# A change to a kernel

A Trainium2 kernel in raw Bass. Each change is traced through the code before it is run; then its result is given, and at the end why.

## The inputs

The reference program's inputs, by name, type and shape:

~~~text
x: float32 [3125, 256]
src: int32 [53125]
dst: int32 [53125]
L0_gnn_ln1_w: float32 [256]
L0_gnn_ln1_b: float32 [256]
L0_gnn_ln2_w: float32 [256]
L0_gnn_ln2_b: float32 [256]
L0_gnn_wq: float32 [256, 256]
L0_gnn_bq: float32 [256]
L0_gnn_wk: float32 [256, 256]
L0_gnn_bk: float32 [256]
L0_gnn_wv: float32 [256, 256]
L0_gnn_bv: float32 [256]
L0_gnn_wskip: float32 [256, 256]
L0_gnn_bskip: float32 [256]
L0_gnn_w1: float32 [256, 512]
L0_gnn_b1: float32 [512]
L0_gnn_w2: float32 [512, 256]
L0_gnn_b2: float32 [256]
L0_ffn_Wr: float32 [256, 8]
L0_ffn_br: float32 [8]
L0_ffn_W1: float32 [8, 256, 512]
L0_ffn_b1: float32 [8, 512]
L0_ffn_W2: float32 [8, 512, 256]
L0_ffn_b2: float32 [8, 256]
L0_ffn_gamma: float32 [256]
L0_ffn_beta: float32 [256]
L1_gnn_W1: float32 [256, 256]
L1_gnn_b1: float32 [256]
L1_gnn_W2: float32 [256, 256]
L1_gnn_b2: float32 [256]
L1_gnn_a: float32 [1]
L1_ffn_Wr: float32 [256, 8]
L1_ffn_br: float32 [8]
L1_ffn_ln_g: float32 [8, 256]
L1_ffn_ln_b: float32 [8, 256]
L1_ffn_W1: float32 [8, 256, 1024]
L1_ffn_b1: float32 [8, 1024]
L1_ffn_W2: float32 [8, 1024, 256]
L1_ffn_b2: float32 [8, 256]
~~~

## The kernel

This version passes the check below. Parts that the changes do not touch are left out, as marked.

~~~python
from contextlib import ExitStack
import math
import concourse.bass as bass
from concourse import mybir
F32 = mybir.dt.float32
F16 = mybir.dt.float16
BF16 = mybir.dt.bfloat16
I32 = mybir.dt.int32
ALU = mybir.AluOpType
ACT = mybir.ActivationFunctionType
AX = mybir.AxisListType.X
P = 128
N = 3125
D = 256
KD = D // P
E = 53125
HEADS = 4
C = D // HEADS
NT = (N + P - 1) // P
TAIL = N - (NT - 1) * P
EC = (E + P - 1) // P
RING = 8
ET = ((E + NT * (P - 1)) // P + RING) // RING * RING
EXPERTS = 8
EPS = 1e-5
FAR = 1e30
GT = 5
GROUPS = NT // GT
GW = GT * P
BT = 256
BATCHES = (2 * N + EXPERTS * (BT - 1)) // BT
# ... lines 32 to 37 stand in the diff
def flat(ap):
    return ap.rearrange("p o d -> p (o d)")
class Scope:
    def __init__(self, nc, ctx, tag):
        self.nc, self.ctx, self.tag = nc, ctx, tag
        self.sems = []
# ... lines 44 to 48 left out
    def sb(self, name, shape, dt=F32):
        return self.ctx.enter_context(self.nc.sbuf_tensor(f"{name}_{self.tag}", shape, dt))
    def ps(self, name, shape, dt=F32):
        return self.ctx.enter_context(self.nc.psum_tensor(f"{name}_{self.tag}", shape, dt))
    def sem(self, name):
        self.sems.append(self.nc.alloc_semaphore(f"{name}_{self.tag}"))
        return self.sems[-1]
def chained(dve, sem):
    step = [0]
    def then(ins):
        step[0] += 1
        ins.then_inc(sem, 1)
        dve.wait_ge(sem, step[0])
    return then
def row(dram, n=D):
    return dram.rearrange("(o d) -> o d", o=1).to_broadcast([P, n])
# ... lines 65 to 71 stand in the diff
        filled = Scope(nc, inner, "const").sem("filled")
        block = inner.enter_context(nc.Block())
        @block.gpsimd
        def _(pool):
# ... lines 76 to 81 stand in the diff
            pool.wait_ge(filled, 2)
            nc.gpsimd.affine_select(out=c["below"][:, :], in_=c["ones"][:, :], compare_op=ALU.is_gt, fill=0.0, base=0,
                                    pattern=[[1, P]], channel_multiplier=-1)
            nc.gpsimd.affine_select(out=c["real"][:, :], in_=c["ones"][:, :], compare_op=ALU.is_gt, fill=0.0, base=TAIL,
                                    pattern=[[0, P]], channel_multiplier=-1)
            for name, ones in (("ident", "ones"), ("ident_b", "ones_b")):
# ... lines 88 to 92 left out
        sc = Scope(nc, ctx, "load")
        cleared, loaded = sc.sem("cleared"), sc.sem("loaded")
        block = ctx.enter_context(nc.Block())
        @block.vector
        def _(dve):
            nc.vector.memset(X[:, NT - 1, :], 0.0).then_inc(cleared, 1)
        @block.sync
        def _(sp):
            sp.dma_start(X[:, 0:NT - 1, :], x[0:(NT - 1) * P, :].rearrange("(b p) d -> p b d", p=P)).then_inc(loaded, 16)
            sp.wait_ge(cleared, 1)
            sp.dma_start(X[0:TAIL, NT - 1, :], x[(NT - 1) * P:N, :]).then_inc(loaded, 16)
            sp.wait_ge(loaded, 32)
def sort_edges(nc, tag, key, other, consts, local_of, other_of, bucket_of, cleared=None):
    with ExitStack() as ctx:
        sc = Scope(nc, ctx, tag)
        key_i = sc.sb("key_i", [P, EC], I32)
# ... lines 109 to 115 stand in the diff
        count = sc.sb("count", [P, NT])
        upto = sc.sb("upto", [P, NT])
        ti = sc.sb("ti", [P, NT], I32)
        tf = sc.sb("tf", [P, NT])
        first = sc.sb("first", [P, NT])
        offset = sc.sb("offset", [P, NT])
# ... lines 122 to 143 stand in the diff
            sp.wait_ge(padded, 2)
            for dram, tile in ((key, key_i), (other, oth_i)):
                sp.dma_start(tile[0:full, :], dram[0:full * EC].rearrange("(p j) -> p j", j=EC)).then_inc(loaded, 16)
                sp.dma_start(tile[full:full + 1, 0:E - full * EC],
                             dram[full * EC:E].rearrange("(p j) -> p j", p=1)).then_inc(loaded, 16)
            if cleared is not None:
# ... lines 150 to 156 left out
        def _(pool):
            if cleared is not None:
                nc.gpsimd.memset(zeros[:, :], 0.0).then_inc(zeros_made, 1)
        @block.vector
        def _(dve):
            then = chained(dve, chain)
            nc.vector.memset(key_i[:, :], NT * P).then_inc(padded, 1)
            nc.vector.memset(oth_i[:, :], 0).then_inc(padded, 1)
            nc.vector.memset(zero[:, :], 0.0)
            nc.vector.memset(other_of[:, ET:ETX], 0)
# ... lines 167 to 182 stand in the diff
                                              member[:, :, :].rearrange("p b j -> p (b j)"),
                                              zero[:, 0:1].to_broadcast([P, NT * EC]), 0.0, ALU.add, ALU.add))
            then(nc.vector.tensor_copy(upto[:, :], running[:, :, EC - 1]))
# ... lines 186 to 198 stand in the diff
                                         offset[:, :, None].to_broadcast([P, NT, EC]), ALU.add))
            then(nc.vector.tensor_tensor(running[:, :, :], running[:, :, :], member[:, :, :], ALU.mult))
            then(nc.vector.tensor_reduce(pos_f[:, :], running[:, :, :].rearrange("p b j -> p j b"), AX, ALU.add))
            then(nc.vector.tensor_scalar(key_i[:, :], pos_f[:, :], -1.0, None, ALU.add))
            then(nc.vector.tensor_scalar(tmp_i[:, :], key_i[:, :], 7, None, ALU.arith_shift_right))
# ... lines 204 to 241 stand in the diff
def layer_norm(nc, tag, src, dst, gamma=None, beta=None, add_to=None):
    with ExitStack() as ctx:
        sc = Scope(nc, ctx, tag)
        stats = sc.sb("stats", [P, NT, 6])
        moments = sc.sb("moments", [P, NT, 2])
        rstd = sc.sb("rstd", [P, NT])
# ... lines 248 to 251 left out
        stats_done, aggregated, scaled = sc.sem("stats_done"), sc.sem("aggregated"), sc.sem("scaled")
        block = ctx.enter_context(nc.Block())
        @block.sync
        def _(sp):
            if gamma is not None:
                sp.dma_start(g_row[:, :], row(gamma)).then_inc(loaded, 16)
                sp.dma_start(b_row[:, :], row(beta)).then_inc(loaded, 16)
        @block.scalar
        def _(act):
            act.wait_ge(aggregated, NT + 1)
            nc.scalar.activation(rstd[:, :], moments[:, :, 1], ACT.Sqrt, bias=eps[:, 0:1]).then_inc(deviated, 1)
# ... lines 263 to 280 stand in the diff
                then(nc.vector.tensor_tensor(dst[:, :, :], dst[:, :, :], g_row[:, None, :].to_broadcast([P, NT, D]), ALU.mult))
                then(nc.vector.tensor_tensor(dst[:, :, :], dst[:, :, :], b_row[:, None, :].to_broadcast([P, NT, D]), ALU.add))
            if add_to is not None:
                then(nc.vector.tensor_tensor(add_to[:, :, :], add_to[:, :, :], dst[:, :, :], ALU.add))
def in_pairs(eng, body):
# ... lines 286 to 291 left out
        sc = Scope(nc, ctx, tag)
        r = sc.sb("r", [P, D])
        loaded, chain = sc.sem("loaded"), sc.sem("chain")
        block = ctx.enter_context(nc.Block())
        @block.sync
        def _(sp):
            if row_dram is not None:
                sp.dma_start(r[:, :], row(row_dram)).then_inc(loaded, 16)
        @block.vector
        def _(dve):
            if row_dram is not None:
                dve.wait_ge(loaded, 16)
            work(r, chained(dve, chain))
# ... lines 305 to 307 left out
def project(nc, tag, consts, source, weights, bias_rows, width, steps, handle, stores):
    with ExitStack() as ctx:
        sc = Scope(nc, ctx, tag)
# ... lines 311 to 319 left out
        block = ctx.enter_context(nc.Block())
        @block.sync
        def _(sp):
            for dram, c0 in weights:
                sp.dma_start(W[:, :, c0:c0 + dram.shape[1]], dram.rearrange("(k p) n -> p k n", p=P)).then_inc(loaded, 16)
            for dram, c0 in bias_rows:
                sp.dma_start(biases[:, c0:c0 + dram.shape[0]], row(dram, dram.shape[0])).then_inc(loaded, 16)
            if stores:
                sp.wait_ge(dve_handled, (NT + 2) * steps)
                for table, buf in stores:
                    sp.dma_start(table.rearrange("(b p) d -> p b d", p=P), buf[:, :, :]).then_inc(stored, 16)
                sp.wait_ge(stored, 16 * len(stores))
        @block.gpsimd
        def _(pool):
            def body(t0, n):
                for u in range(n):
                    pool.wait_ge(pe_turned, t0 * 2 + (u + 1) * 2)
                    nc.gpsimd.tensor_copy(placed[:, u, :], flat(source[:, at(t0 + u), :])).then_inc(pool_placed, 1)
            in_pairs(pool, body)
        @block.tensor
        def _(pe):
            nc.tensor.sem_inc(pe_turned, 4)
            nc.tensor.sem_inc(pe_projected, 2)
            pe.wait_ge(loaded, 16 * (len(weights) + len(bias_rows)))
            def body(t0, n):
                for u in range(n):
                    pe.wait_ge(pool_placed, t0 + (u + 1))
                    pe.wait_ge(act_turned, t0 + (u + 1))
                    for k in range(KD):
                        nc.tensor.transpose(ps_turn[u][:, k * P:(k + 1) * P], placed[:, u, k * P:(k + 1) * P],
                                            consts["ident"][:, :]).then_inc(pe_turned, 1)
                for u in range(n):
                    pe.wait_ge(act_turned, t0 + (u + 3))
                    pe.wait_ge(dve_handled, t0 * steps + (u + 1) * steps)
                    for c0 in range(0, width, 512):
                        w = min(512, width - c0)
                        for k in range(KD):
                            mm = nc.tensor.matmul(out[u][:, c0:c0 + w], turned[:, u, k * P:(k + 1) * P],
                                                  W[:, k, c0:c0 + w], start=(k == 0), stop=(k == KD - 1))
                    mm.then_inc(pe_projected, 1)
            in_pairs(pe, body)
        @block.scalar
        def _(act):
            nc.scalar.sem_inc(act_turned, 2)
            def body(t0, n):
                for u in range(n):
                    act.wait_ge(pe_turned, t0 * 2 + (u + 3) * 2)
                    act.wait_ge(pe_projected, t0 + (u + 1))
                    nc.scalar.activation(turned[:, u, :], ps_turn[u][:, :], ACT.Copy).then_inc(act_turned, 1)
            in_pairs(act, body)
        @block.vector
        def _(dve):
            nc.vector.sem_inc(dve_handled, 2 * steps)
# ... lines 373 to 376 left out
                    def then(ins):
                        made[0] += 1
                        ins.then_inc(dve_handled, 1)
# ... lines 380 to 383 left out
def turn_nodes(nc, tag, consts, source, dest):
    with ExitStack() as ctx:
        sc = Scope(nc, ctx, tag)
# ... lines 387 to 389 left out
        block = ctx.enter_context(nc.Block())
        @block.gpsimd
        def _(pool):
            def body(t0, n):
                for u in range(n):
                    pool.wait_ge(pe_turned, t0 * 2 + (u + 1) * 2)
                    nc.gpsimd.tensor_copy(placed[:, u, :], flat(source[:, at(t0 + u), :])).then_inc(pool_placed, 1)
            in_pairs(pool, body)
        @block.tensor
        def _(pe):
            nc.tensor.sem_inc(pe_turned, 4)
            def body(t0, n):
                for u in range(n):
                    pe.wait_ge(pool_placed, t0 + (u + 1))
                    pe.wait_ge(act_turned, t0 + (u + 1))
                    for k in range(KD):
                        nc.tensor.transpose(ps_turn[u][:, k * P:(k + 1) * P], placed[:, u, k * P:(k + 1) * P],
                                            consts["ident"][:, :]).then_inc(pe_turned, 1)
            in_pairs(pe, body)
        @block.scalar
        def _(act):
            nc.scalar.sem_inc(act_turned, 2)
            def body(t0, n):
                for u in range(n):
                    act.wait_ge(pe_turned, t0 * 2 + (u + 3) * 2)
                    nc.scalar.activation(dest[:, :, at((t0 + u) * P, P)], ps_turn[u][:, :].rearrange("p (k n) -> p k n", k=KD),
                                         ACT.Copy).then_inc(act_turned, 1)
            in_pairs(act, body)
# ... lines 418 to 421 left out
SLOTS = 4
LEAD = 4
# ... lines 424 to 429 left out
def done(eng, sem, i, s, lag=0):
# ... lines 431 to 445 left out
def attention_scores(nc, consts, k_table, Q3, edges, scores, most):
    local_of, other_of, bucket_of = edges
    with ExitStack() as ctx:
        sc = Scope(nc, ctx, "score")
# ... lines 450 to 462 left out
        indexed, begun, cleared = sc.sem("indexed"), sc.sem("begun"), sc.sem("cleared")
# ... lines 464 to 467 left out
        block = ctx.enter_context(nc.Block())
        @block.gpsimd
        def _(pool):
            gather_rows(nc, pool, k_table, rows, index, indexed, begun, gathered)
        @block.scalar
        def _(act):
# ... lines 474 to 477 left out
            def turn(i, s):
# ... lines 479 to 484 left out
                nc.scalar.activation(away[:, v, :, :].rearrange("p g e -> p (g e)"), ps_turn[u][:, :], ACT.Copy, bias=-FAR,
                                     scale=FAR).then_inc(act_away, 1)
# ... lines 487 to 505 left out
                    tr = nc.tensor.transpose(ps_turn[u][:, g * P:(g + 1) * P], onehot[:, u, g, :], consts["ident"][:, :])
# ... lines 507 to 616 left out
    local_of, other_of, bucket_of = edges
    with ExitStack() as ctx:
        sc = Scope(nc, ctx, "attend")
# ... lines 620 to 629 left out
        indexed, begun, cleared, each_added = sc.sem("indexed"), sc.sem("begun"), sc.sem("cleared"), sc.sem("each_added")
        dve_onehot, pe_turned, act_turned, pe_most = (sc.sem(s) for s in ("dve_onehot", "pe_turned", "act_turned", "pe_most"))
        dve_less, act_exp, dve_message, pe_summed = (sc.sem(s) for s in ("dve_less", "act_exp", "dve_message", "pe_summed"))
        block = ctx.enter_context(nc.Block())
        @block.gpsimd
        def _(pool):
            gather_rows(nc, pool, v_table, rows, index, indexed, begun, gathered)
# ... lines 637 to 760 left out
    local_of, other_of, bucket_of = edges
    with ExitStack() as ctx:
        sc = Scope(nc, ctx, tag)
# ... lines 764 to 768 left out
        indexed, begun, cleared, each_added = sc.sem("indexed"), sc.sem("begun"), sc.sem("cleared"), sc.sem("each_added")
        dve_onehot, pe_summed = sc.sem("dve_onehot"), sc.sem("pe_summed")
        block = ctx.enter_context(nc.Block())
        @block.gpsimd
        def _(pool):
            gather_rows(nc, pool, table, rows, index, indexed, begun, gathered)
        @block.scalar
        def _(act):
            for s in range(STEPS):
                copy_index(nc, index, other_of, s * STEP, s, indexed)
            with act.Fori(0, ET // RING) as i:
                for s in range(STEPS):
                    done(act, pe_summed, i, s)
                    copy_index(nc, index, other_of, i * RING + (s * STEP + RING), s, indexed)
# ... lines 783 to 816 left out
        sc = Scope(nc, ctx, "join")
        none = sc.sb("none", [P, NT, HEADS])
        chain = sc.sem("chain")
        block = ctx.enter_context(nc.Block())
        @block.vector
        def _(dve):
            then = chained(dve, chain)
            den = total[:, :, D:AW]
            then(nc.vector.tensor_scalar(none[:, :, :], den, 0.0, None, ALU.is_equal))
            then(nc.vector.tensor_tensor(none[:, :, :], none[:, :, :], den, ALU.add))
            then(nc.vector.reciprocal(none[:, :, :], none[:, :, :]))
            for h in range(HEADS):
                part = total[:, :, h * C:(h + 1) * C]
                then(nc.vector.tensor_tensor(part, part, none[:, :, h:h + 1].to_broadcast([P, NT, C]), ALU.mult))
            then(nc.vector.tensor_tensor(skip[:, :, :], skip[:, :, :], total[:, :, 0:D], ALU.add))
            then(nc.vector.tensor_tensor(X[:, :, :], X[:, :, :], skip[:, :, :], ALU.add))
def divide_by_count(nc, tag, total, table=None, bias=None, slope=None, residual=None, dest=None, add_to=None):
    with ExitStack() as ctx:
        sc = Scope(nc, ctx, tag)
# ... lines 836 to 841 left out
        block = ctx.enter_context(nc.Block())
        @block.sync
        def _(sp):
            if table is not None:
                sp.wait_ge(divided, 1)
                sp.dma_start(table.rearrange("(b p) d -> p b d", p=P), total[:, :, 0:D]).then_inc(stored, 16)
                sp.wait_ge(stored, 16)
            else:
                sp.dma_start(b_row[:, :], row(bias)).then_inc(loaded, 16)
                sp.dma_start(a[:, :], row(slope, 1)).then_inc(loaded, 16)
        @block.vector
        def _(dve):
            then = chained(dve, chain)
            count = total[:, :, D]
# ... lines 856 to 876 left out
def top_two(nc, sc, then, consts, probs, T):
    found = []
    left = probs
    for n in range(2):
        best = sc[f"best{n}"]
        first = sc[f"first{n}"]
# ... lines 883 to 903 left out
def softmax_steps(nc, dve, then, peak, sums, x, T, exp_asked, exp_done, n):
    shape = [P, T, x.shape[2]]
    then(nc.vector.tensor_reduce(peak[:, :], x[:, :, :], AX, ALU.max))
    nc.vector.tensor_tensor(x[:, :, :], x[:, :, :], peak[:, :, None].to_broadcast(shape), ALU.subtract).then_inc(exp_asked, 1)
# ... lines 908 to 911 left out
def route_all(nc, consts, U, Wr, br, chosen, gate):
    capacity = float(math.ceil(N * 1.25 / EXPERTS))
    with ExitStack() as ctx:
        sc = Scope(nc, ctx, "route")
# ... lines 916 to 925 left out
        total = sc.ps("total", [P, D])
        loaded, chain, summed = sc.sem("loaded"), sc.sem("chain"), sc.sem("summed")
        exp_asked, exp_done = sc.sem("exp_asked"), sc.sem("exp_done")
        block = ctx.enter_context(nc.Block())
        @block.sync
        def _(sp):
            sp.dma_start(wr[:, :, :].rearrange("p d e -> p (d e)"), row(Wr.rearrange("d e -> (d e)"), D * EXPERTS)).then_inc(loaded, 16)
            sp.dma_start(br_row[:, 0, :], row(br, EXPERTS)).then_inc(loaded, 16)
        @block.tensor
        def _(pe):
            nc.tensor.matmul(total[:, :], consts["real"][:, :], U[:, NT - 1, :], start=True, stop=False)
            for t in range(NT - 1):
                mm = nc.tensor.matmul(total[:, :], consts["ones"][:, :], U[:, t, :], start=False, stop=(t == NT - 2))
            mm.then_inc(summed, 1)
        @block.scalar
        def _(act):
            for n, x in enumerate((rw, rw, two)):
                act.wait_ge(exp_asked, n + 1)
                nc.scalar.activation(x[:, :, :], x[:, :, :], ACT.Exp).then_inc(exp_done, 1)
        @block.vector
        def _(dve):
            then = chained(dve, chain)
            dve.wait_ge(loaded, 32)
            dve.wait_ge(summed, 1)
# ... lines 950 to 966 left out
def route_each(nc, consts, logits, br, gate, put, get, expert_of):
    with ExitStack() as ctx:
        sc = Scope(nc, ctx, "each")
# ... lines 970 to 973 left out
        running = sc.sb("running", [P, EXPERTS, NT])
        zero = sc.sb("zero", [P, 1])
        upto, count = sc.sb("upto", [P, EXPERTS]), sc.sb("count", [P, EXPERTS])
        batches_i, batches = sc.sb("batches_i", [P, EXPERTS], I32), sc.sb("batches", [P, EXPERTS])
        first, offset = sc.sb("first", [P, EXPERTS]), sc.sb("offset", [P, EXPERTS])
        place, missing = sc.sb("place", [P, NT]), sc.sb("missing", [P, NT])
        begun, begun_sum = sc.sb("begun", [1, BATCHES, EXPERTS]), sc.sb("begun_sum", [1, BATCHES])
        ps_before, ps_total = sc.ps("before", [P, BANK]), sc.ps("total", [P, BANK])
        loaded, chain, exp_asked, exp_done = sc.sem("loaded"), sc.sem("chain"), sc.sem("exp_asked"), sc.sem("exp_done")
        counted, summed = sc.sem("counted"), sc.sem("summed")
        block = ctx.enter_context(nc.Block())
        wide = [P, NT, EXPERTS]
        @block.sync
        def _(sp):
            sp.dma_start(br_row[:, :], row(br, EXPERTS)).then_inc(loaded, 16)
        @block.scalar
        def _(act):
            act.wait_ge(exp_asked, 1)
            nc.scalar.activation(logits[:, :, :], logits[:, :, :], ACT.Exp).then_inc(exp_done, 1)
        @block.tensor
        def _(pe):
            pe.wait_ge(counted, 1)
            nc.tensor.matmul(ps_before[:, 0:EXPERTS], consts["below"][:, :], count[:, :], start=True, stop=True)
            nc.tensor.matmul(ps_total[:, 0:EXPERTS], consts["ones"][:, :], count[:, :], start=True,
                             stop=True).then_inc(summed, 1)
        @block.vector
        def _(dve):
# ... lines 1001 to 1012 left out
            ones = [one[:, :, :].rearrange("p t e -> p e t") for _, _, one in found]
# ... lines 1014 to 1019 left out
            nc.vector.tensor_tensor(count[:, 1:], upto[:, 1:], upto[:, 0:EXPERTS - 1], ALU.subtract).then_inc(counted, 1)
            dve.wait_ge(summed, 1)
# ... lines 1022 to 1026 left out
            then(nc.vector.tensor_tensor(first[:, :], first[:, :], batches[:, :], ALU.subtract))
            then(nc.vector.scalar_tensor_tensor(out=offset[:, :], in0=first[:, :], scalar=float(BT),
                                                in1=ps_before[:, 0:EXPERTS], op0=ALU.mult, op1=ALU.add))
            then(nc.vector.tensor_tensor(offset[:, 1:], offset[:, 1:], upto[:, 0:EXPERTS - 1], ALU.subtract))
            then(nc.vector.tensor_tensor(running[:, :, :], running[:, :, :],
                                         offset[:, :, None].to_broadcast([P, EXPERTS, NT]), ALU.add))
# ... lines 1033 to 1039 stand in the diff
            then(nc.vector.tensor_tensor(begun[:, :, :],
                                         consts["iota_tf"][0:1, 0:BATCHES, None].to_broadcast([1, BATCHES, EXPERTS]),
                                         first[0:1, None, :].to_broadcast([1, BATCHES, EXPERTS]), ALU.is_ge))
            then(nc.vector.tensor_reduce(begun_sum[:, :], begun[:, :, :], AX, ALU.add))
            then(nc.vector.tensor_scalar(expert_of[:, :], begun_sum[:, :], -1.0, None, ALU.add))
def run_experts(nc, consts, U, put, expert_of, params, affine, batch_in, batch_out):
# ... lines 1046 to 1049 left out
    with ExitStack() as ctx:
        sc = Scope(nc, ctx, "experts")
# ... lines 1052 to 1072 left out
        block = ctx.enter_context(nc.Block())
# ... lines 1074 to 1085 left out
        def _(sp):
# ... lines 1087 to 1098 left out
            for s in slots:
                sp.dma_start(x[s][:, :, :], rows_of(batch_in, s)).then_inc(x_loaded[s], 16)
            with sp.Fori(1, rounds) as i:
                for s in slots:
                    sp.wait_ge(dve_y, i * (WSLOTS * V) + ((s + 1 - WSLOTS) * V + V))
                    load_weights(i, s)
                    sp.dma_start(x[s][:, :, :], rows_of(batch_in, i * WSLOTS + s)).then_inc(x_loaded[s], 16)
# ... lines 1106 to 1119 left out
        def _(pe):
# ... lines 1121 to 1129 left out
            def body(i, s, first, last):
# ... lines 1131 to 1133 left out
                for j in range(J):
                    pe.wait_ge(act_h, i * (WSLOTS * J) + (s * J + j + 1))
                    for k in range(KD):
                        mm = nc.tensor.matmul(ps_h[j % 2][:, 0:BT], w1[s][:, k, j * P:(j + 1) * P], xe[:, u, k, :],
                                              start=(k == 0), stop=(k == KD - 1))
                    mm.then_inc(pe_h, 1)
# ... lines 1140 to 1144 left out
                for v in range(V):
                    pe.wait_ge(dve_y, i * (WSLOTS * V) + (s * V + v + 1))
                    for j in range(J):
                        mm = nc.tensor.matmul(ps_y[v][:, 0:D], hid[:, j, v * P:(v + 1) * P], w2[s][:, j, :],
                                              start=(j == 0), stop=(j == J - 1))
                    mm.then_inc(pe_y, 1)
# ... lines 1151 to 1153 left out
        def _(act):
            nc.scalar.sem_inc(act_h, 2)
            def body(i, s, first, last):
                act.wait_ge(loaded[s], i * (16 * loads) + 16 * loads)
                for j in range(J):
                    act.wait_ge(pe_h, i * (WSLOTS * J) + (s * J + j + 1))
                    nc.scalar.activation(hid[:, j, :], ps_h[j % 2][:, 0:BT], ACT.Gelu, bias=b1c[s][:, j:j + 1]).then_inc(act_h, 1)
            each(act, body)
        @block.vector
        def _(dve):
            nc.vector.sem_inc(dve_xe, 2 * KD)
            nc.vector.sem_inc(dve_y, V)
# ... lines 1166 to 1185 left out
        sc = Scope(nc, ctx, "join_experts")
# ... lines 1187 to 1189 left out
        block = ctx.enter_context(nc.Block())
        @block.gpsimd
        def _(pool):
            for t in range(NT):
                for k in range(2):
                    pool.indirect_dma_start(rows[:, t, k, :], None, batch_out,
                                            bass.IndirectOffsetOnAxis(ap=get[:, t, k:k + 1], axis=0)).then_inc(
                                                gathered[t // GT], 16)
        @block.vector
        def _(dve):
            then = chained(dve, chain)
            for g in range(GROUPS):
                dve.wait_ge(gathered[g], 16 * 2 * GT)
                lot = rows[:, g * GT:(g + 1) * GT, :, :]
                cur = X[:, g * GT:(g + 1) * GT, :]
                then(nc.vector.tensor_tensor(lot, lot, gate[:, g * GT:(g + 1) * GT, :, None].to_broadcast([P, GT, 2, D]),
                                             ALU.mult))
                then(nc.vector.tensor_tensor(cur, cur, lot[:, :, 0, :], ALU.add))
                nc.vector.tensor_tensor(cur, cur, lot[:, :, 1, :], ALU.add).then_inc(joined, 1)
        @block.sync
        def _(sp):
            for g in range(GROUPS):
                sp.wait_ge(joined, g + 1)
                full = GT if g < GROUPS - 1 else GT - 1
                b0 = g * GT
                sp.dma_start(out[b0 * P:(b0 + full) * P, :].rearrange("(b p) d -> p b d", p=P),
                             X[:, b0:b0 + full, :]).then_inc(stored, 16)
            sp.dma_start(out[(NT - 1) * P:N, :], X[0:TAIL, NT - 1, :]).then_inc(stored, 16)
            sp.wait_ge(stored, 16 * (GROUPS + 1))
def feed_forward(nc, tag, uT, acc, F, experts, params, gate, chosen=None, affine=None):
# ... lines 1220 to 1222 left out
    half = GW // 2
    with ExitStack() as ctx:
        sc = Scope(nc, ctx, tag)
# ... lines 1226 to 1242 left out
        block = ctx.enter_context(nc.Block())
        def each(eng, body, before=None, after=None):
# ... lines 1245 to 1281 left out
        def _(pool):
            def body(s, e, g, step):
# ... lines 1284 to 1287 left out
                if affine:
                    pool.wait_ge(pool_x, step * xs + KD)
                    nc.gpsimd.sem_inc(started, 1)
# ... lines 1291 to 1293 left out
            def before(s, ep):
                pool.wait_ge(loaded[s], ep * (16 * loads) + 16 * loads)
                nc.gpsimd.sem_inc(started, 1)
            each(pool, body, before)
        @block.tensor
        def _(pe):
            nc.tensor.sem_inc(pe_h, 2)
            def before(s, ep):
                pe.wait_ge(loaded[s], ep * (16 * loads) + 16 * loads)
                nc.tensor.sem_inc(started, 1)
            def body(s, e, g, step):
                pe.wait_ge(pool_x, step * xs + xs)
                for j in range(J):
                    pe.wait_ge(act_h, step * J + (j + 1))
                    for a in range(2):
                        for k in range(KD):
                            mm = nc.tensor.matmul(ps_h[j % 2][:, a, 0:half], w1[s][:, k, j * P:(j + 1) * P],
                                                  xe[:, k, a * half:(a + 1) * half], start=(k == 0), stop=(k == KD - 1))
                    mm.then_inc(pe_h, 1)
                pe.wait_ge(act_h, step * J + (J + 2))
                for v in range(GT):
                    pe.wait_ge(dve_part, step * GT + (v + 1 if v == 0 else v))
                    for j in range(J):
                        mm = nc.tensor.matmul(ps_y[v % 2][:, :], hid[:, j, v * P:(v + 1) * P], w2[s][:, j, :],
                                              start=(j == 0), stop=(j == J - 1))
                    mm.then_inc(pe_y, 1)
            each(pe, body, before)
        @block.scalar
        def _(act):
            nc.scalar.sem_inc(act_h, 2)
            def before(s, ep):
                act.wait_ge(loaded[s], ep * (16 * loads) + 16 * loads)
                nc.scalar.sem_inc(started, 1)
            def body(s, e, g, step):
                for j in range(J):
                    act.wait_ge(pe_h, step * J + (j + 3))
                    nc.scalar.activation(hid[:, j, :].rearrange("p (a n) -> p a n", a=2), ps_h[j % 2][:, :, 0:half], ACT.Gelu,
                                         bias=b1c[s][:, j:j + 1]).then_inc(act_h, 1)
            each(act, body, before)
        @block.vector
        def _(dve):
            nc.vector.sem_inc(dve_part, 1)
            nc.vector.sem_inc(dve_acc, 2)
            nc.vector.sem_inc(weights_used, slots)
            def before(s, ep):
                dve.wait_ge(loaded[s], ep * (16 * loads) + 16 * loads)
                nc.vector.sem_inc(started, 1)
            def body(s, e, g, step):
                for v in range(GT):
                    dve.wait_ge(pe_y, step * GT + (v + 1))
                    dve.wait_ge(dve_acc, step * GT + (v + 2))
                    nc.vector.tensor_tensor(part[:, v % 2, :], ps_y[v % 2][:, :], b2r[s][:, :], ALU.add).then_inc(dve_part, 1)
                    dve.wait_ge(dve_part, step * GT + (v + 2))
                    cur = flat(acc[:, at(g * GT + v), :])
                    nc.vector.scalar_tensor_tensor(out=cur, in0=part[:, v % 2, :], scalar=gate(g * GT + v, e, s), in1=cur,
                                                   op0=ALU.mult, op1=ALU.add).then_inc(dve_acc, 1)
            def after(s, ep):
                dve.wait_ge(dve_acc, (ep * slots + (s + 1)) * (GROUPS * GT) + 2)
                nc.vector.sem_inc(weights_used, 1)
            each(dve, body, before, after)
def program(nc, x, src, dst, ln1_w, ln1_b, ln2_w, ln2_b, wq, bq, wk, bk, wv, bv, wskip, bskip, w1, b1, w2, b2,
# ... lines 1355 to 1361 stand in the diff
        c = constants(nc, keep)
        def edge_lists(name):
            return (keep.sb(f"{name}_local", [P, ETX]), keep.sb(f"{name}_other", [P, ETX], I32),
                    keep.sb(f"{name}_bucket", [1, LEAD + ETX + LEAD], I32))
        by_dst, by_src = edge_lists("dst"), edge_lists("src")
        sort_edges(nc, "sort_dst", dst, src, c, by_dst[0], by_dst[1], by_dst[2], cleared=batch_in)
        sort_edges(nc, "sort_src", src, dst, c, by_src[0], by_src[1], by_src[2])
        X = keep.sb("X", [P, NT, D])
        U = keep.sb("U", [P, NT, D])
        load_nodes(nc, x, X)
        layer_norm(nc, "ln_x0", X, U)
        with ExitStack() as part:
            loc = Scope(nc, part, "att")
            Q3 = loc.sb("Q3", [P, NT, 3 * D], BF16)
            with ExitStack() as inner:
                kv = Scope(nc, inner, "kv")
                H, K, V = kv.sb("H", [P, NT, D]), kv.sb("K", [P, NT, D]), kv.sb("V", [P, NT, D])
# ... lines 1379 to 1409 left out
            total = loc.sb("total", [P, NT, AW])
# ... lines 1411 to 1429 left out
        with ExitStack() as part:
            loc = Scope(nc, part, "hyper")
            H, total = loc.sb("H", [P, NT, D]), loc.sb("total", [P, NT, AW])
# ... lines 1433 to 1479 left out
~~~

## The check

Each version is built for the chip and then run in the instruction-level simulator with its race detector on. The run must end, and the outputs must be finite and agree with the reference within bounds. A version can fail by a data race, a semaphore race, a deadlock, NaN or inf, wrong values, a read of memory that it has not written, or a refusal by the build. The simulator fills memory that was never written with NaN and refuses most reads of bytes that still belong to an earlier tile. The race detector takes semaphore waits and drains, with what follows from them, as order. Queue order serves between TensorE's matmuls and transposes, except in the row-tile case below; on another engine it does not order a compute instruction's write after an earlier compute instruction's read, whatever the distance. It also counts as data races, when nothing orders them, two engines on one PSUM bank and 32-partition quadrant, reads included; two matmuls from different row tiles of one tiling mode into one bank and quadrant; and two Pool instructions in which different Q7 cores both read or both write the same 16 partitions, the cores being counted from each operand's start partition. A wait on an engine's compute instruction covers its earlier compute instructions. Most reads of SBUF or PSUM bytes last written under another tensor's name are refused, padding included.

## Change 1, to the kernel above

~~~diff
--- before.py
+++ after.py
@@ -32,6 +32,8 @@
 WSLOTS = 4
 ETX = ET + RING
 BANK = 512
+TCOLS = (ETX + P - 1) // P
+COLS = 4
 AW = D + HEADS
 def at(i, n=1):
     return bass.ds(i, n)
@@ -65,7 +67,8 @@
 def constants(nc, sc):
     c = {"iota_t": sc.sb("iota_t", [P, ET], F16), "iota_l": sc.sb("iota_l", [P, P], F16),
          "iota_lf": sc.sb("iota_lf", [P, P]), "iota_b": sc.sb("iota_b", [P, NT]), "iota_tf": sc.sb("iota_tf", [1, ETX]),
-         "iota_e": sc.sb("iota_e", [P, EXPERTS]), "below": sc.sb("below", [P, P]), "ones": sc.sb("ones", [P, P]),
+         "iota_e": sc.sb("iota_e", [P, EXPERTS]), "spare": sc.sb("spare", [P, 2]), "tile_no": sc.sb("tile_no", [P, TCOLS]),
+         "below": sc.sb("below", [P, P]), "ones": sc.sb("ones", [P, P]),
          "real": sc.sb("real", [P, P]), "ident": sc.sb("ident", [P, P]), "ident_b": sc.sb("ident_b", [P, P], BF16),
          "ones_b": sc.sb("ones_b", [P, P], BF16)}
     with ExitStack() as inner:
@@ -76,6 +79,10 @@
             for name, n in (("iota_t", ET), ("iota_l", P), ("iota_lf", P), ("iota_b", NT), ("iota_tf", ETX)):
                 nc.gpsimd.iota(c[name][:, :], [[1, n]], base=0, channel_multiplier=0, allow_small_or_imprecise_dtypes=True)
             nc.gpsimd.iota(c["iota_e"][:, :], [[1, EXPERTS]], base=-EXPERTS, channel_multiplier=0,
+                           allow_small_or_imprecise_dtypes=True)
+            nc.gpsimd.iota(c["spare"][:, :], [[P, 2]], base=BATCHES * BT + 1, channel_multiplier=1,
+                           allow_small_or_imprecise_dtypes=True)
+            nc.gpsimd.iota(c["tile_no"][:, :], [[P, TCOLS]], base=0, channel_multiplier=1,
                            allow_small_or_imprecise_dtypes=True)
             nc.gpsimd.memset(c["ones_b"][:, :], 1.0).then_inc(filled, 1)
             nc.gpsimd.memset(c["ones"][:, :], 1.0).then_inc(filled, 1)
@@ -109,7 +116,9 @@
         oth_i = sc.sb("oth_i", [P, EC], I32)
         tmp_i = sc.sb("tmp_i", [P, EC], I32)
         bucket_f = sc.sb("bucket_f", [P, EC])
-        pay = sc.sb("pay", [P, 3, EC])
+        pay = sc.sb("pay", [P, 2, EC])
+        less_pay = sc.sb("less_pay", [P, 2, EC])
+        less_lane = sc.sb("less_lane", [P, EC + COLS])
         member = sc.sb("member", [P, NT, EC])
         running = sc.sb("running", [P, NT, EC])
         zero = sc.sb("zero", [P, 1])
@@ -122,22 +131,27 @@
         pos_f = sc.sb("pos_f", [P, EC])
         tile_f = sc.sb("tile_f", [P, EC])
         lane_f = sc.sb("lane_f", [P, EC])
-        bfl = sc.sb("bfl", [1, ETX])
-        in_tile = sc.sb("in_tile", [P, 2, ET], F16)
-        in_lane = sc.sb("in_lane", [P, 2, 3, P], F16)
+        begun = sc.sb("begun", [P, TCOLS, NT])
+        begun_sum = sc.sb("begun_sum", [P, TCOLS])
+        in_tile = sc.sb("in_tile", [P, COLS, ET], F16)
+        in_lane = sc.sb("in_lane", [P, COLS, 2, P], F16)
+        distance = sc.sb("distance", [P, 2, P], F16)
         zl = sc.sb("zl", [P, P], F16)
         zeros = sc.sb("zeros", [P, 8 * D])
         zr = sc.sb("zr", [P, ET], F16)
-        merged = sc.sb("merged", [P, ET])
-        begun = running[0:1, :, :].rearrange("p b j -> p (b j)")[:, 0:NT * (ETX // 2)].rearrange("p (t b) -> p t b", b=NT)
-        ps = [sc.ps(f"sorted{k}", [P, 512]) for k in range(3)]
-        ps_before = sc.ps("before", [P, NT])
-        ps_total = sc.ps("total", [P, NT])
+        upper_i, part_i = sc.sb("upper_i", [P, ET], I32), sc.sb("part_i", [P, ET], I32)
+        ps = [sc.ps(f"sorted{k}", [P, BANK]) for k in range(2)]
+        ps_before = sc.ps("before", [P, BANK])
+        ps_total = sc.ps("total", [P, BANK])
+        ps_bucket = sc.ps("bucket", [1, TCOLS * P])
         loaded, padded, chain = sc.sem("loaded"), sc.sem("padded"), sc.sem("chain")
         counted, summed = sc.sem("counted"), sc.sem("summed")
-        onehots, onehots_used = sc.sem("onehots"), sc.sem("onehots_used")
+        ranked, turned_row, prepared = sc.sem("ranked"), sc.sem("turned_row"), sc.sem("prepared")
+        dve_onehots, act_distance, act_lanes, onehots_used = (sc.sem(n) for n in (
+            "dve_onehots", "act_distance", "act_lanes", "onehots_used"))
         zeros_made, zeroed = sc.sem("zeros_made"), sc.sem("zeroed")
         full = E // EC
+        assert EC % COLS == 0
         block = ctx.enter_context(nc.Block())
         @block.sync
         def _(sp):
@@ -167,16 +181,18 @@
             nc.vector.memset(local_of[:, ET:ETX], -1.0)
             nc.vector.memset(bucket_of[:, :], 0)
             nc.vector.memset(zl[:, :], 0.0)
+            nc.vector.memset(less_lane[:, :], 0.0)
             then(nc.vector.memset(zr[:, :], 0.0))
             dve.wait_ge(loaded, 64)
             then(nc.vector.tensor_scalar(tmp_i[:, :], key_i[:, :], 7, None, ALU.arith_shift_right))
             then(nc.vector.tensor_copy(bucket_f[:, :], tmp_i[:, :]))
             then(nc.vector.tensor_scalar(tmp_i[:, :], key_i[:, :], P - 1, None, ALU.bitwise_and))
-            then(nc.vector.tensor_scalar(pay[:, 0, :], tmp_i[:, :], 1.0, None, ALU.add))
-            then(nc.vector.tensor_scalar(tmp_i[:, :], oth_i[:, :], 6, None, ALU.arith_shift_right))
+            then(nc.vector.tensor_scalar(pay[:, 0, :], tmp_i[:, :], 8.0, 8.0, ALU.mult, ALU.add))
+            then(nc.vector.tensor_scalar(tmp_i[:, :], oth_i[:, :], 9, None, ALU.arith_shift_right))
+            then(nc.vector.tensor_tensor(pay[:, 0, :], pay[:, 0, :], tmp_i[:, :], ALU.add))
+            then(nc.vector.tensor_scalar(tmp_i[:, :], oth_i[:, :], 511, None, ALU.bitwise_and))
             then(nc.vector.tensor_copy(pay[:, 1, :], tmp_i[:, :]))
-            then(nc.vector.tensor_scalar(tmp_i[:, :], oth_i[:, :], 63, None, ALU.bitwise_and))
-            then(nc.vector.tensor_copy(pay[:, 2, :], tmp_i[:, :]))
+            then(nc.vector.tensor_scalar(less_pay[:, :, :], pay[:, :, :], -1.0, None, ALU.mult))
             then(nc.vector.tensor_tensor(member[:, :, :], bucket_f[:, None, :].to_broadcast([P, NT, EC]),
                                          consts["iota_b"][:, :, None].to_broadcast([P, NT, EC]), ALU.is_equal))
             then(nc.vector.tensor_tensor_scan(running[:, :, :].rearrange("p b j -> p (b j)"),
@@ -186,13 +202,13 @@
             then(nc.vector.tensor_copy(count[:, 0:1], upto[:, 0:1]))
             nc.vector.tensor_tensor(count[:, 1:NT], upto[:, 1:NT], upto[:, 0:NT - 1], ALU.subtract).then_inc(counted, 1)
             dve.wait_ge(summed, 1)
-            then(nc.vector.tensor_scalar(ti[:, :], ps_total[:, :], float(P - 1), None, ALU.add))
+            then(nc.vector.tensor_scalar(ti[:, :], ps_total[:, 0:NT], float(P - 1), None, ALU.add))
             then(nc.vector.tensor_scalar(ti[:, :], ti[:, :], 7, None, ALU.arith_shift_right))
             then(nc.vector.tensor_copy(tf[:, :], ti[:, :]))
             then(nc.vector.tensor_tensor_scan(first[:, :], tf[:, :], zero[:, 0:1].to_broadcast([P, NT]), 0.0,
                                               ALU.add, ALU.add))
             then(nc.vector.tensor_tensor(first[:, :], first[:, :], tf[:, :], ALU.subtract))
-            then(nc.vector.scalar_tensor_tensor(out=offset[:, :], in0=first[:, :], scalar=float(P), in1=ps_before[:, :],
+            then(nc.vector.scalar_tensor_tensor(out=offset[:, :], in0=first[:, :], scalar=float(P), in1=ps_before[:, 0:NT],
                                                 op0=ALU.mult, op1=ALU.add))
             then(nc.vector.tensor_tensor(offset[:, 1:NT], offset[:, 1:NT], upto[:, 0:NT - 1], ALU.subtract))
             then(nc.vector.tensor_tensor(running[:, :, :], running[:, :, :],
@@ -204,38 +220,71 @@
             then(nc.vector.tensor_copy(tile_f[:, :], tmp_i[:, :]))
             then(nc.vector.tensor_scalar(tmp_i[:, :], key_i[:, :], P - 1, None, ALU.bitwise_and))
             then(nc.vector.tensor_copy(lane_f[:, :], tmp_i[:, :]))
-            half = ETX // 2
-            for h in range(2):
-                then(nc.vector.tensor_tensor(begun, consts["iota_tf"][0:1, h * half:(h + 1) * half, None].to_broadcast([1, half, NT]),
-                                             first[0:1, None, :].to_broadcast([1, half, NT]), ALU.is_ge))
-                then(nc.vector.tensor_reduce(bfl[:, h * half:(h + 1) * half], begun, AX, ALU.add))
-            then(nc.vector.tensor_scalar(bucket_of[:, LEAD:LEAD + ETX], bfl[:, :], -1.0, None, ALU.add))
-            nc.vector.sem_inc(onehots_used, 2)
-            with dve.Fori(0, EC // 2) as i:
-                for u in range(2):
-                    j = i * 2 + u
-                    dve.wait_ge(onehots_used, j + 1)
+            nc.vector.tensor_scalar(less_lane[:, 0:EC], lane_f[:, :], -1.0, None, ALU.mult).then_inc(prepared, 1)
+            then(nc.vector.tensor_tensor(begun[:, :, :], consts["tile_no"][:, :, None].to_broadcast([P, TCOLS, NT]),
+                                         first[:, None, :].to_broadcast([P, TCOLS, NT]), ALU.is_ge))
+            nc.vector.tensor_reduce(begun_sum[:, :], begun[:, :, :], AX, ALU.add).then_inc(ranked, 1)
+            nc.vector.sem_inc(onehots_used, COLS)
+            dve.wait_ge(turned_row, 1)
+            then(nc.vector.tensor_scalar(bucket_of[:, LEAD:LEAD + ETX], ps_bucket[:, 0:ETX], -1.0, None, ALU.add))
+            with dve.Fori(0, EC // COLS) as i:
+                for u in range(COLS):
+                    j = i * COLS + u
+                    dve.wait_ge(onehots_used, i * COLS + (u + 1))
                     nc.vector.tensor_scalar(in_tile[:, u, :], consts["iota_t"][:, :], tile_f[:, at(j)], None,
-                                            ALU.is_equal).then_inc(onehots, 1)
-                    for k in range(3):
-                        nc.vector.tensor_scalar(in_lane[:, u, k, :], consts["iota_l"][:, :], lane_f[:, at(j)],
-                                                pay[:, k, at(j)], ALU.is_equal, ALU.mult).then_inc(onehots, 1)
-            dve.wait_ge(onehots_used, EC + 2)
-            then(nc.vector.tensor_scalar(local_of[:, 0:ET], ps[0][:, 0:ET], -1.0, None, ALU.add))
-            then(nc.vector.tensor_copy(merged[:, :], ps[2][:, 0:ET]))
-            then(nc.vector.scalar_tensor_tensor(out=other_of[:, 0:ET], in0=ps[1][:, 0:ET], scalar=64.0, in1=merged[:, :],
+                                            ALU.is_equal).then_inc(dve_onehots, 1)
+                    if u % 2 == 0:
+                        for k in range(2):
+                            nc.vector.tensor_scalar(in_lane[:, u, k, :], consts["iota_l"][:, :], lane_f[:, at(j)],
+                                                    pay[:, k, at(j)], ALU.is_equal, ALU.mult).then_inc(dve_onehots, 1)
+            dve.wait_ge(onehots_used, EC + COLS)
+            then(nc.vector.tensor_copy(upper_i[:, :], ps[0][:, 0:ET]))
+            then(nc.vector.tensor_scalar(part_i[:, :], upper_i[:, :], 3, None, ALU.arith_shift_right))
+            then(nc.vector.tensor_scalar(local_of[:, 0:ET], part_i[:, :], -1.0, None, ALU.add))
+            then(nc.vector.tensor_scalar(part_i[:, :], upper_i[:, :], 7, None, ALU.bitwise_and))
+            then(nc.vector.scalar_tensor_tensor(out=other_of[:, 0:ET], in0=part_i[:, :], scalar=512.0, in1=ps[1][:, 0:ET],
                                                 op0=ALU.mult, op1=ALU.add))
+        @block.scalar
+        def _(act):
+            nc.scalar.sem_inc(act_lanes, COLS)
+            act.wait_ge(prepared, 1)
+            def measure(j, v):
+                nc.scalar.activation(distance[:, v, :], consts["iota_l"][:, :], ACT.Abs,
+                                     bias=less_lane[:, at(j)]).then_inc(act_distance, 1)
+            measure(1, 0)
+            with act.Fori(0, EC // COLS) as i:
+                for v in range(COLS // 2):
+                    u = 2 * v + 1
+                    if v < COLS // 2 - 1:
+                        act.wait_ge(act_lanes, i * COLS + (COLS + 2 * (v + 1) - 2))
+                        measure(i * COLS + (u + 2), v + 1)
+                    act.wait_ge(act_distance, i * (COLS // 2) + (v + 1))
+                    act.wait_ge(onehots_used, i * COLS + (u + 1))
+                    for k in range(2):
+                        nc.scalar.activation(in_lane[:, u, k, :], distance[:, v, :], ACT.Relu,
+                                             scale=less_pay[:, k, at(i * COLS + u)],
+                                             bias=pay[:, k, at(i * COLS + u)]).then_inc(act_lanes, 1)
+                act.wait_ge(act_lanes, i * COLS + (COLS + 2))
+                measure(i * COLS + (COLS + 1), 0)
         @block.tensor
         def _(pe):
             pe.wait_ge(counted, 1)
-            nc.tensor.matmul(ps_before[:, :], consts["below"][:, :], count[:, :], start=True, stop=True)
-            nc.tensor.matmul(ps_total[:, :], consts["ones"][:, :], count[:, :], start=True, stop=True).then_inc(summed, 1)
-            for k in range(3):
+            nc.tensor.matmul(ps_before[:, 0:NT], consts["below"][:, :], count[:, :], start=True, stop=True)
+            nc.tensor.matmul(ps_total[:, 0:NT], consts["ones"][:, :], count[:, :], start=True,
+                             stop=True).then_inc(summed, 1)
+            for k in range(2):
                 nc.tensor.matmul(ps[k][:, 0:ET], zl[:, :], zr[:, :], start=True, stop=False, skip_group_check=True)
-            with pe.Fori(0, EC // 2) as i:
-                for u in range(2):
-                    pe.wait_ge(onehots, i * 8 + (4 * u + 4))
-                    for k in range(3):
+            pe.wait_ge(ranked, 1)
+            for n in range(TCOLS):
+                mm = nc.tensor.matmul(ps_bucket[:, n * P:(n + 1) * P], begun_sum[:, n:n + 1], consts["ident"][:, :],
+                                      start=True, stop=True)
+            mm.then_inc(turned_row, 1)
+            with pe.Fori(0, EC // COLS) as i:
+                for u in range(COLS):
+                    pe.wait_ge(dve_onehots, i * (2 * COLS) + (2 * u + 3 if u % 2 == 0 else 2 * u + 2))
+                    if u % 2:
+                        pe.wait_ge(act_lanes, i * COLS + (u + 1 + COLS))
+                    for k in range(2):
                         mm = nc.tensor.matmul(ps[k][:, 0:ET], in_lane[:, u, k, :], in_tile[:, u, :],
                                               start=False, stop=False, skip_group_check=True)
                     mm.then_inc(onehots_used, 1)
@@ -263,18 +312,22 @@
         @block.vector
         def _(dve):
             nc.vector.memset(eps[:, :], EPS).then_inc(aggregated, 1)
-            with dve.Fori(0, NT) as t:
-                nc.vector.bn_stats(flat(stats[:, at(t), :]), flat(src[:, at(t), :])).then_inc(stats_done, 1)
+            with dve.Fori(0, GROUPS) as g:
+                for v in range(GT):
+                    t = g * GT + v
+                    nc.vector.bn_stats(flat(stats[:, at(t), :]), flat(src[:, at(t), :])).then_inc(stats_done, 1)
             dve.wait_ge(stats_done, NT)
             for t in range(NT):
                 nc.vector.bn_aggr(moments[:, t, :], stats[:, t, :]).then_inc(aggregated, 1)
             then = chained(dve, chain)
             dve.wait_ge(deviated, 1)
             then(nc.vector.reciprocal(rstd[:, :], rstd[:, :]))
-            with dve.Fori(0, NT) as t:
-                nc.vector.tensor_scalar(flat(dst[:, at(t), :]), flat(src[:, at(t), :]),
-                                        flat(moments[:, at(t), 0:1]), rstd[:, at(t)],
-                                        ALU.subtract, ALU.mult).then_inc(scaled, 1)
+            with dve.Fori(0, GROUPS) as g:
+                for v in range(GT):
+                    t = g * GT + v
+                    nc.vector.tensor_scalar(flat(dst[:, at(t), :]), flat(src[:, at(t), :]),
+                                            flat(moments[:, at(t), 0:1]), rstd[:, at(t)],
+                                            ALU.subtract, ALU.mult).then_inc(scaled, 1)
             dve.wait_ge(scaled, NT)
             if gamma is not None:
                 dve.wait_ge(loaded, 32)
@@ -1033,7 +1086,8 @@
             for k in range(2):
                 then(nc.vector.tensor_tensor(member[:, :, :], running[:, :, :], ones[k], ALU.mult))
                 then(nc.vector.tensor_reduce(place[:, :], member[:, :, :].rearrange("p e t -> p t e"), AX, ALU.add))
-                then(nc.vector.tensor_scalar(missing[:, :], place[:, :], 0.0, float(BATCHES * BT + k + 1), ALU.is_equal, ALU.mult))
+                then(nc.vector.tensor_scalar(missing[:, :], place[:, :], 0.0, consts["spare"][:, k:k + 1], ALU.is_equal,
+                                             ALU.mult))
                 then(nc.vector.tensor_tensor(missing[:, :], missing[:, :], place[:, :], ALU.add))
                 then(nc.vector.tensor_scalar(put[:, :, k], missing[:, :], -1.0, None, ALU.add))
                 then(nc.vector.tensor_scalar(get[:, :, k], place[:, :], -1.0, 0.0, ALU.add, ALU.max))
@@ -1355,7 +1409,7 @@
             fWr, fbr, fW1, fb1, fW2, fb2, gamma, beta, hW1, hb1, hW2, hb2, slope,
             mWr, mbr, ln_g, ln_b, mW1, mb1, mW2, mb2, out):
     tables = [nc.dram_tensor(f"table{n}", (NT * P, D), F32, kind="Internal").ap() for n in range(6)]
-    batch_in = nc.dram_tensor("batch_in", (BATCHES * BT + 2, D), F32, kind="Internal").ap()
+    batch_in = nc.dram_tensor("batch_in", (BATCHES * BT + 2 * P, D), F32, kind="Internal").ap()
     batch_out = nc.dram_tensor("batch_out", (BATCHES * BT, D), F32, kind="Internal").ap()
     with ExitStack() as ctx:
         keep = Scope(nc, ctx, "keep")
~~~

### Trace

1. Hunks in order.
   - Constants: `TCOLS`, `COLS` added.
   - `constants`: new tiles `spare` [P,2] and `tile_no` [P,TCOLS], and two Pool iotas that fill them.
   - `sort_edges` buffers: `pay` goes to two planes. `less_pay`, `less_lane`, `begun`, `begun_sum`, `distance`, `upper_i` and `part_i` are new. `bfl` and `merged` are gone. PSUM becomes two `ps`, plus `before`, `total` and `bucket`. Semaphores are renamed and added.
   - DVE packing: the local index and the high bits of the other index share one payload.
   - DVE after ranking, ACT block (new), PE loop: one-hots split between DVE and ACT, four slots. The bucket row is turned by PE.
   - `layer_norm`: loops of 25 become 5 by 5.
   - `route_each`: the missing row comes from `spare`. `program`: `batch_in` gets 2*P spare rows.

2. Numbers. NT=25, EC=53252//128=416, ET=(56300//128=439, +8=447)//8*8=440, ETX=448. TCOLS=575//128=4, and EC/COLS=104 with no remainder, so the assert holds. BATCHES=8290//256=32, and BATCHES*BT=8192.

3. Packing range. `pay[0]` is local*8+8+(other>>9). The largest value is 127*8+8+6=1030, and `pay[1]` is at most 511. Both are exact in `in_lane`'s F16, which holds integers to 2048. The one-hot products add to an fp32 accumulation, one edge per place. Unpacking: `upper_i>>3` gives local+1, and minus 1 is local; `upper_i & 7` gives 0..6, times 512 plus `ps[1]` is other. An empty place gives 0, so local is -1 and other is 0, as before.
   Padding edges have key 3200, bucket 25, no member, position 0, `key_i` -1 and tile -1. Their `in_tile` row is all zero, so whatever their lane holds adds nothing.

4. Does ACT's formula give the same lane one-hot? `ACT.Abs` with bias `less_lane` gives |l-lane|, from 0 to 127. `ACT.Relu` with scale -pay and bias pay gives pay at distance 0 and pay*(1-d)≤0, hence 0, elsewhere. Integers are exact in fp32. The Trainium skill's ScalarE page says scale and bias may be per-partition pointer operands applied before the function, and that `relu` and `abs` are in every table set. The operands are [P,1] fp32 in SBUF, which is legal.

5. ACT trips. `act_lanes` starts at 4 and `measure(1, 0)` is distance number 1.
   - i=0: v=0 waits act_lanes≥4 and measures column 3 in slot 1 (number 2). It then waits act_distance≥1 and onehots_used≥2, and writes lanes for u=1 (act_lanes 6). v=1 waits act_distance≥2 and onehots_used≥4, and writes u=3 (8). The tail waits ≥6 and measures column 5 in slot 0 (number 3).
   - i=50: the slot 1 rewrite waits ≥204=4+200, meaning all lanes of trips 0..49, including the readers of slot 1. Slot 0's distance is number 101, and the wait is 101.
   - i=103: the last measure takes column 417, and `less_lane` has 420.
   Does a distance write pass an earlier ACT read that only queue order separates? No: the waits `i * COLS + (COLS + 2 * (v + 1) - 2)` and `i * COLS + (COLS + 2)` name the readers.

6. Are `less_lane` columns 416..419 written? `nc.vector.memset(less_lane[:, :], 0.0)` carries no increment, but the next instruction, `then(nc.vector.memset(zr...))`, is waited on and covers it. The later write of 0:EC increments `prepared`, which ACT awaits; `pay`, `less_pay` and `lane_f` are chained before it.

7. PE and DVE counts. Per trip DVE adds 3, 1, 3, 1, totals 3, 4, 7, 8. PE waits 3, 4, 7, 8 beyond 8i. For odd u it also waits act_lanes at 4i+6 and 4i+8, matching step 5. onehots_used starts at 4 and gains 1 per column. Rewriting slot u at column j waits j+1=4+(j-3), so column j-4 is finished, on DVE and on ACT alike. At the end `EC + COLS`=420=4+416. Last trip: DVE reaches 832 and PE waits 824+8.

8. Can different increments meet one wait on `onehots_used`? DVE's `sem_inc(onehots_used, COLS)` precedes DVE's one-hots, and PE's first increment follows `dve_onehots`≥3, so PE's increments come after the initial four. `act_lanes` and `act_distance` are raised by ACT alone, and `dve_onehots` by DVE alone. One writer chain per semaphore.

9. Does anything wait in a circle? DVE: counted, wait summed, prepared, ranked, wait turned_row. PE: wait counted, summed, zero matmuls, wait ranked, turned_row, loop. ACT waits prepared, then onehots_used≥2, which DVE supplies before its turned_row wait. In the loop ACT runs up to four columns ahead and needs only PE's earlier columns. DVE needs no ACT semaphore. No cycle.

10. Bucket row. `tile_no[p,n]`=128n+p. `begun` counts buckets whose `first` is at most that tile. `first` is the same on all partitions, since `ps_total` comes from `ones`. The matmul of `begun_sum[:, n:n+1]` with `ident` puts begun_sum[m,n] at column 128n+m, and DVE reads 0:448 of 512 written columns. Each matmul uses `start=True` in the same bank; the Trainium skill's PSUM page says that clears bits and not data, and nothing accumulates there, so earlier quarters stay. `ps` accumulates in other banks.

11. PSUM space and conflicts: five tensors of 2 KiB each, [1,512] fp32 being a full bank too. DVE's reads of `ps_total` and `ps_before` can overlap PE's zero matmuls on `ps`, and the `ps_bucket` read follows turned_row; all are separate banks. `scalar_tensor_tensor` has `part_i` in SBUF and only `ps[1]` in PSUM, so one PSUM input.

12. SBUF: the sort scope grows by about 6.4 KiB. Its printed tiles (two of 41600 B, the rest around 40 KB) with constants and edge lists stay near 140 KB of roughly 208 KiB. The lasting growth is 24 B, and the later totals cannot be formed.

13. DVE chaining of the unpack: each of `upper_i`, `part_i` and `local_of` goes through `then`, so rewriting `part_i` follows its reader. Mixed int32 and fp32 inputs (`pay[0]` plus `tmp_i`) convert on load; the Trainium skill's VectorE page gives fp32 compute with integers converted, exact below 2^24.

14. `spare[p,k]`=8193+128k+p, so the put row is 8192+128k+p, at most 8447; `batch_in` has 8192+256=8448 rows. In range, and unique over partitions within one DMA, which the DMA page asks for. The scatter and the clearing lines are left out. The printed pieces fix no 8194, and the real rows keep their place. Both iotas stand before the `filled` increments on Pool.

15. `layer_norm`: t=5g+v covers 0..24 once, and stats_done and scaled still reach 25. Each tile writes separate columns.

16. Weighing: no fault found. The riskiest new access is ACT's rewrite of `distance` and odd `in_lane` slots; it is closed by the `act_lanes` waits and `act.wait_ge(onehots_used, i * COLS + (u + 1))`. What remains is a build rule on mixed dtypes or an unprinted use of `batch_in`. The forecast is a pass.

Verdict before the run: it passes the check (chance of passing: 88 in 100).

### Result

The version passed the check.

## Why change 1 passed

A near version failed with a data race:

~~~text
RaceCondition: Single-core race (core 0)
WRITE(distance_sort_dst) without proper synchronization with prior op READ(distance_sort_dst) which is Activation instruction #6, but this WRITE is only synchronized with Activation instructions through #4.
Prior Instruction I-331 : ACT Activation out=[dt.float16@in_lane_sort_dst_set+896:[[1024, 128], [1, 128]]] in=[dt.float16@distance_sort_dst_set+128:[[256, 128], [1, 128]], dt.float32@pay_sort_dst_set:R[Activation_tmp_327][[832, 128], [1, 1]], dt.float32@less_pay_sort_dst_set:R[Activation_tmp_329][[832, 128], [1, 1]], 0] func=ActivationFunctionType.Relu  update:S[act_lanes_sort_dst]++1
[cut]
~~~

From that version to this one:

~~~diff
--- before.py
+++ after.py
@@ -247,4 +247,5 @@
         @block.scalar
         def _(act):
+            nc.scalar.sem_inc(act_lanes, COLS)
             act.wait_ge(prepared, 1)
             def measure(j, v):
@@ -256,4 +257,5 @@
                     u = 2 * v + 1
                     if v < COLS // 2 - 1:
+                        act.wait_ge(act_lanes, i * COLS + (COLS + 2 * (v + 1) - 2))
                         measure(i * COLS + (u + 2), v + 1)
                     act.wait_ge(act_distance, i * (COLS // 2) + (v + 1))
@@ -263,5 +265,5 @@
                                              scale=less_pay[:, k, at(i * COLS + u)],
                                              bias=pay[:, k, at(i * COLS + u)]).then_inc(act_lanes, 1)
-                act.wait_ge(act_lanes, i * COLS + (COLS - 2))
+                act.wait_ge(act_lanes, i * COLS + (COLS + 2))
                 measure(i * COLS + (COLS + 1), 0)
         @block.tensor
@@ -282,5 +284,5 @@
                     pe.wait_ge(dve_onehots, i * (2 * COLS) + (2 * u + 3 if u % 2 == 0 else 2 * u + 2))
                     if u % 2:
-                        pe.wait_ge(act_lanes, i * COLS + (u + 1))
+                        pe.wait_ge(act_lanes, i * COLS + (u + 1 + COLS))
                     for k in range(2):
                         mm = nc.tensor.matmul(ps[k][:, 0:ET], in_lane[:, u, k, :], in_tile[:, u, :],
~~~

The place most easily broken is ACT's reuse of the two `distance` slots. In the near version, counted from the start of ACT's work, #1 and #2 are the measures of slots 0 and 1, #3 and #4 the Relus of u=1, #5 and #6 those of u=3. The message agrees: #6 writes `in_lane` at +896 (u=3, k=1) and reads `distance` at +128, slot 1. The racing write is not printed. Only `measure(i * COLS + (u + 2), v + 1)` rewrites slot 1, so it is likely that measure in the next trip. Before it the near version had only the tail's `i * COLS + (COLS - 2)`, which is 2 at i=0 and covers #4.

Here `nc.scalar.sem_inc(act_lanes, COLS)` starts the count at 4, and `act.wait_ge(act_lanes, i * COLS + (COLS + 2 * (v + 1) - 2))` asks 8 at i=1: 4 plus all four Relus, #6 included. At i=0 it asks 4, already there. The tail's 6 covers the u=1 Relus that read slot 0, and PE's odd waits are raised by `COLS` to match.

The deciding rule is the check's: on an engine other than TensorE, queue order does not order a compute instruction's write after an earlier compute instruction's read. The Trainium skill calls ScalarE's queue strict FIFO and says back-to-back ACTIVATEs overlap; harm on a chip was not run.

The trace in hindsight. The forecast was right. Step 5 decided it: its waits of 4, 6 and 204 recount correctly and name the readers of both `distance` slots. Step 14's uniqueness "within one DMA" and the clearing of `batch_in` rest on left-out lines. The pass settles, for the simulator and build only, step 16's doubts about mixed dtypes and unprinted uses of `batch_in`, and the later SBUF totals that step 12 could not form.

To carry over. When one engine reuses a small ring of scratch slots inside a loop, check for each slot that a wait or an explicit drain before its rewrite covers that slot's last reader, in the previous trip or the same one, not only the readers of the other slot.
